# Final combine of the four expert outputs with the residual: new staging buffers, work split between the vector and tensor engines, and stores from the residual tile

A Trainium2 kernel in raw Bass, reviewed for correctness before it was run.

## The reference

~~~python
import numpy as np
import jax
import jax.numpy as jnp
def _softmax(x, axis=-1):
    return jax.nn.softmax(x, axis=axis)
def _gelu(x):
    return jax.nn.gelu(x, approximate=True)
def _silu(x):
    return jax.nn.silu(x)
def _sigmoid(x):
    return jax.nn.sigmoid(x)
def _layernorm(x, axis=-1, eps=1e-05):
    m = jnp.mean(x, axis=axis, keepdims=True)
    v = jnp.var(x, axis=axis, keepdims=True)
    return (x - m) / jnp.sqrt(v + eps)
def _scatter_add(tgt, idx, src, axis=0):
    return tgt.at[idx].add(src)
def _segment_sum(src, seg, n):
    return jax.ops.segment_sum(src, seg, n)
kernel_name = 'mk_xattn_ffn_d1_seqx_r8_9e6e47'
def setup_inputs(seed: int=0):
    np.random.seed(seed)
    _w = jnp.asarray
    def _rec_inputs():
        import jax
        import jax.numpy as jnp
        _rk = jax.random.key(seed)
        x = -0.0002928 + 1 * jax.random.normal(jax.random.fold_in(_rk, 1), (16, 128, 256), jnp.float32)
        _lenS = 128 - jax.random.randint(jax.random.fold_in(_rk, 7), (16,), 0, max(1, 128 // 4) + 1, jnp.int32)
        _lenS2 = 128 - jax.random.randint(jax.random.fold_in(_rk, 8), (16,), 0, max(1, 128 // 4) + 1, jnp.int32)
        fside_S2_0 = -0.00337071 + 1.01897 * jax.random.normal(jax.random.fold_in(_rk, 11), (128,), jnp.float32)
        _ctx_2048P = jax.random.normal(jax.random.fold_in(_rk, 12), (16, 16, 256), jnp.float32)
        _ctx_2048c = jax.random.dirichlet(jax.random.fold_in(_rk, 512), 0.3 * jnp.ones((16,), jnp.float32), (16, 128))
        _ctx_2048t = jnp.einsum('bsk,bkd->bsd', _ctx_2048c, _ctx_2048P)
        _ctx_2048t = _ctx_2048t * jax.lax.rsqrt(jnp.mean(jnp.square(_ctx_2048t)) + 1e-12) * 0.953939
        ctx_2048 = 0.000675642 + 1.00031 * (_ctx_2048t + 0.3 * jax.random.normal(jax.random.fold_in(_rk, 612), (16, 128, 256), jnp.float32))
        return (x, fside_S2_0, ctx_2048)
    x, fside_S2_0, ctx_2048 = _rec_inputs()
    def _L0_xattn_setup():
        import jax, jax.numpy as jnp
        import numpy as np
        key = jax.random.key(seed)
        ks = jax.random.split(key, 5)
        B, D, L, NH = (2, 128, 256, 8)
        H = D // NH
        return {'v': jax.random.normal(ks[0], (B, D, L), jnp.float32), 'k': jax.random.normal(ks[1], (H, L), jnp.float32) * 0.1, 'bias': jax.random.normal(ks[2], (D,), jnp.float32), 'x1': jax.random.normal(ks[3], (B, D, L), jnp.float32), 'x2': jax.random.normal(ks[4], (B, D, L), jnp.float32), 'num_heads': NH}
    _L0_xattn_all = _L0_xattn_setup()
    _L0_xattn_in = {k: v for k, v in _L0_xattn_all.items() if k in ('k',)}
    del _L0_xattn_all
    def _L0_ffn_setup():
        import jax, jax.numpy as jnp
        import numpy as np
        DIM = 256
        INTER = 176
        E = 16
        TOPK = 4
        G = 4
        TOPK_G = 2
        N_SHARED = 2
        SHARED_INTER = N_SHARED * INTER
        ROUTE_SCALE = 1.0
        def _moe_forward(x, Wg, W1, W3, W2, Ws1, Ws3, Ws2):
            B, S, D = x.shape
            xt = x.reshape(-1, D)
            T = xt.shape[0]
            scores = jax.nn.softmax(xt @ Wg.T, axis=-1)
            sg = scores.reshape(T, G, E // G)
            group_scores = sg.max(axis=-1)
            gidx = jax.lax.top_k(group_scores, TOPK_G)[1]
            gmask = jax.nn.one_hot(gidx, G, dtype=jnp.float32).sum(axis=1) > 0
            masked = jnp.where(gmask[:, :, None], sg, -jnp.inf).reshape(T, E)
            topi = jax.lax.top_k(masked, TOPK)[1]
            weights = jnp.take_along_axis(scores, topi, axis=1) * ROUTE_SCALE
            combine = jnp.zeros((T, E), xt.dtype).at[jnp.arange(T)[:, None], topi].add(weights)
            h = jax.nn.silu(jnp.einsum('td,eid->eti', xt, W1)) * jnp.einsum('td,eid->eti', xt, W3)
            expert_out = jnp.einsum('eti,edi->etd', h, W2)
            y = jnp.einsum('etd,te->td', expert_out, combine)
            z = jax.nn.silu(xt @ Ws1.T) * (xt @ Ws3.T) @ Ws2.T
            return (y + z).reshape(B, S, D)
        key = jax.random.key(seed)
        ks = jax.random.split(key, 8)
        s = 0.02
        x = jax.random.normal(ks[0], (1, 256, DIM), dtype=jnp.float32)
        Wg = jax.random.normal(ks[1], (E, DIM), dtype=jnp.float32) * s
        W1 = jax.random.normal(ks[2], (E, INTER, DIM), dtype=jnp.float32) * s
        W3 = jax.random.normal(ks[3], (E, INTER, DIM), dtype=jnp.float32) * s
        W2 = jax.random.normal(ks[4], (E, DIM, INTER), dtype=jnp.float32) * s
        Ws1 = jax.random.normal(ks[5], (SHARED_INTER, DIM), dtype=jnp.float32) * s
        Ws3 = jax.random.normal(ks[6], (SHARED_INTER, DIM), dtype=jnp.float32) * s
        Ws2 = jax.random.normal(ks[7], (DIM, SHARED_INTER), dtype=jnp.float32) * s
        return {'x': x, 'Wg': Wg, 'W1': W1, 'W3': W3, 'W2': W2, 'Ws1': Ws1, 'Ws3': Ws3, 'Ws2': Ws2}
    _L0_ffn_all = _L0_ffn_setup()
    _L0_ffn_in = {k: v for k, v in _L0_ffn_all.items() if k in ('Wg', 'W1', 'W3', 'W2', 'Ws1', 'Ws3', 'Ws2')}
    del _L0_ffn_all
    return {'x': x, 'fside_S2_0': fside_S2_0, 'ctx_2048': ctx_2048, 'L0_xattn_k': _L0_xattn_in['k'], 'L0_ffn_Wg': _L0_ffn_in['Wg'], 'L0_ffn_W1': _L0_ffn_in['W1'], 'L0_ffn_W3': _L0_ffn_in['W3'], 'L0_ffn_W2': _L0_ffn_in['W2'], 'L0_ffn_Ws1': _L0_ffn_in['Ws1'], 'L0_ffn_Ws3': _L0_ffn_in['Ws3'], 'L0_ffn_Ws2': _L0_ffn_in['Ws2']}
def reference(x, fside_S2_0, ctx_2048, L0_xattn_k, L0_ffn_Wg, L0_ffn_W1, L0_ffn_W3, L0_ffn_W2, L0_ffn_Ws1, L0_ffn_Ws3, L0_ffn_Ws2):
    import jax
    import jax.numpy as jnp
    def _L0_xattn_ref(v, k, bias, x1, x2, num_heads):
        import jax, jax.numpy as jnp
        import numpy as np
        B, D, L = v.shape
        H = D // num_heads
        fft_size = 2 * L
        vr = v.reshape(B, H, num_heads, L)
        x1r = x1.reshape(B, H, num_heads, L)
        x2r = x2.reshape(B, H, num_heads, L)
        kv = vr[:, :, :, None, :] * x2r[:, :, None, :, :]
        k_f = jnp.fft.rfft(k.astype(jnp.float32), n=fft_size)
        y = jnp.fft.irfft(jnp.fft.rfft(kv, n=fft_size) * k_f[None, :, None, None, :], n=fft_size)[..., :L]
        skip = bias.astype(jnp.float32).reshape(H, num_heads)[None, :, :, None, None]
        y = y + kv * skip
        out = jnp.einsum('bhijl,bhil->bhjl', y, x1r)
        return out.reshape(B, D, L)
    def _L0_ffn_ref(x, Wg, W1, W3, W2, Ws1, Ws3, Ws2):
        import jax, jax.numpy as jnp
        import numpy as np
        DIM = 256
        INTER = 176
        E = 16
        TOPK = 4
        G = 4
        TOPK_G = 2
        N_SHARED = 2
        SHARED_INTER = N_SHARED * INTER
        ROUTE_SCALE = 1.0
        def _moe_forward(x, Wg, W1, W3, W2, Ws1, Ws3, Ws2):
            B, S, D = x.shape
            xt = x.reshape(-1, D)
            T = xt.shape[0]
            scores = jax.nn.softmax(xt @ Wg.T, axis=-1)
            sg = scores.reshape(T, G, E // G)
            group_scores = sg.max(axis=-1)
            gidx = jax.lax.top_k(group_scores, TOPK_G)[1]
            gmask = jax.nn.one_hot(gidx, G, dtype=jnp.float32).sum(axis=1) > 0
            masked = jnp.where(gmask[:, :, None], sg, -jnp.inf).reshape(T, E)
            topi = jax.lax.top_k(masked, TOPK)[1]
            weights = jnp.take_along_axis(scores, topi, axis=1) * ROUTE_SCALE
            combine = jnp.zeros((T, E), xt.dtype).at[jnp.arange(T)[:, None], topi].add(weights)
            h = jax.nn.silu(jnp.einsum('td,eid->eti', xt, W1)) * jnp.einsum('td,eid->eti', xt, W3)
            expert_out = jnp.einsum('eti,edi->etd', h, W2)
            y = jnp.einsum('etd,te->td', expert_out, combine)
            z = jax.nn.silu(xt @ Ws1.T) * (xt @ Ws3.T) @ Ws2.T
            return (y + z).reshape(B, S, D)
        return _moe_forward(x, Wg, W1, W3, W2, Ws1, Ws3, Ws2)
    x = x + _L0_xattn_ref(_layernorm(x, axis=-1), L0_xattn_k, fside_S2_0, ctx_2048, ctx_2048, 8)
    x = x + _L0_ffn_ref(_layernorm(x, axis=-1), L0_ffn_Wg, L0_ffn_W1, L0_ffn_W3, L0_ffn_W2, L0_ffn_Ws1, L0_ffn_Ws3, L0_ffn_Ws2)
    return x
_drawn_inputs = setup_inputs
def setup_inputs(seed=0):
    import zlib
    import numpy as np
    out = dict(_drawn_inputs(seed))
    spreads = {}
    factors = {'L0_ffn_Wg': 8.0,
     'L0_ffn_W1': 8.0,
     'L0_ffn_W3': 8.0,
     'L0_ffn_W2': 8.0,
     'L0_ffn_Ws1': 8.0,
     'L0_ffn_Ws3': 8.0,
     'L0_ffn_Ws2': 8.0}
    for name, (base, spread) in spreads.items():
        noise = np.random.default_rng([zlib.crc32(name.encode()), seed]).standard_normal(out[name].shape)
        drawn = base * np.exp(spread * noise) if base else spread * noise
        out[name] = jnp.asarray(drawn.astype(out[name].dtype))
    for name, factor in factors.items():
        out[name] = (out[name] * factor).astype(out[name].dtype)
    return out
~~~

## The kernel before

This version passed the check below.

Parts that the change does not touch are left out, as marked.

~~~python
from contextlib import ExitStack
import numpy as np
import concourse.bass as bass
from concourse import mybir
ALU = mybir.AluOpType
ACT = mybir.ActivationFunctionType
AX_X = mybir.AxisListType.X
F32 = mybir.dt.float32
BF16 = mybir.dt.bfloat16
I32 = mybir.dt.int32
U32 = mybir.dt.uint32
P = 128
B, D, L = 16, 128, 256
H, C = 16, 8
HH = H // 2
UNITS = B * D // P
LB = L // P
KV = HH * P
EPS = 1e-5
E, TOPK, G = 16, 4, 4
GE = E // G
TOP_G = 2
INTER = 176
HI = INTER // 2
NSH = 2
TOK = B * D
REGION = TOK + P
TILES = TOK * TOPK // P + E
ROW = L + 2 * E
SW = NSH * INTER
CHUNKS = tuple((c, min(P, SW - c)) for c in range(0, SW, P))
GT = 4
GROUPS = UNITS // GT
TB = GT
BATCHES = UNITS // TB
ROUTE0 = 6
KEEP_WARM = 16
LATE = 4
EARLY = 7
FIN = 8
DEPTH = 4
def build(nc, x_d, ctx_d, ctxt_d, ctxr_d, k_d, bias_d, wg_d, w13_d, w2_d, ws13_d, ws2_d, out_d):
    kpad_d = nc.dram_tensor("kpad_scratch", (H, 3 * P), F32, kind="Internal").ap()
    rows_d = nc.dram_tensor("rows_scratch", ((E + 1) * REGION, ROW), F32, kind="Internal").ap()
    y_d = nc.dram_tensor("y_scratch", (TOPK * TOK + 2 * E * P, L), F32, kind="Internal").ap()
    with ExitStack() as ctx:
        def sb(name, shape, dt=F32):
            return ctx.enter_context(nc.sbuf_tensor(name, shape, dt))
        def sem(name):
            return ctx.enter_context(nc.semaphore(name))
        heads_ps = [ctx.enter_context(nc.psum_tensor(f"heads{i}", [P, 1024], F32)) for i in range(2)]
        bank = [heads_ps[i // 2][:, i % 2 * 512:(i % 2 + 1) * 512] for i in range(4)]
        bank += [ctx.enter_context(nc.psum_tensor(f"bank{i}", [P, 512], F32)) for i in range(4, 8)]
        w13 = sb("w13", [P, E, LB, 2 * INTER])
        ws13 = sb("ws13", [P, LB, 2, SW])
        ws2 = sb("ws2", [P, len(CHUNKS), L])
        w2 = sb("w2", [HI, E, 2, L])
        wg = sb("wg", [P, LB, E])
# ... lines 59 to 101 left out
        NE = TB * E
        SMALL = 192
        ROUTING = 18 * NE + SMALL
        tmp = [late[:, 0:ROUTING], late[:, ROUTING:2 * ROUTING], late[:, 0:ROUTING], wide_rep[:, 0:ROUTING]]
        wide_m = kv_flat[0:1, 2048:2048 + TILES * E].rearrange("p (t e) -> p t e", e=E)
        meta = kv_flat[0:1, 2048 + TILES * E:2048 + TILES * (E + 6)].rearrange("p (i t) -> p i t", i=6)
        tf = toep[:].rearrange("p h l -> p (h l)")
        cut = [0]
        def carve(n):
            cut[0] += n
            return tf[:, cut[0] - n:cut[0]]
        xg = [carve(ROW) for _ in range(DEPTH)]
        x_tr = [carve(L).rearrange("p (b n) -> p b n", b=LB) for _ in range(2)]
        act1 = [carve(INTER) for _ in range(2)]
        hid = [carve(INTER) for _ in range(2)]
        hid_tr = [carve(2 * P)[0:HI, :].rearrange("p (b n) -> p b n", b=2) for _ in range(2)]
        y_sb = [carve(L) for _ in range(DEPTH)]
        gate_c = [carve(2) for _ in range(DEPTH)]
        act_s = [kv_flat[:, 3 * GT * P:4 * GT * P], prod[:, 0, 0:2, :].rearrange("p h l -> p (h l)")]
        hid_s = [mem.rearrange("p (c n) -> p c n", c=len(CHUNKS))
                 for mem in (wide_rep[:, 2560:2560 + 3 * GT * P], kv_flat[:, 0:3 * GT * P])]
        dest_i = [sb(f"dest_i{i}", [P, 1], I32) for i in range(DEPTH)]
        fin = [mem[:, TOPK * L * i:TOPK * L * (i + 1)].rearrange("p (k l) -> p k l", k=TOPK)
               for mem in (wide_rep,
                           xn_tr_all[:].rearrange("p u b n -> p (u b n)")) for i in range(FIN // 2)]
        fin_a, fin_b, fin_o = ([kv_flat[:, (3 * i + n) * L:(3 * i + n + 1) * L] for i in range(DEPTH)]
                               for n in range(3))
        y_ps = [mem[:, :].rearrange("p (h l) -> p h l", l=L) for mem in heads_ps]
        o_ps = bank[4][:, 0:L]
        g_ps = bank[5][:, 0:L]
        tr_ps = bank[6][:, 0:L].rearrange("p (b n) -> p b n", b=LB)
        xn_ps = bank[7][:, 0:L].rearrange("p (b n) -> p b n", b=LB)
        logit_ps = bank[7][:, 256:256 + E]
        rank_ps = [bank[i][:, at:at + NE].rearrange("p (t e) -> p t e", e=E) for i, at in
                   ((5, 256), (5, 256), (6, 0), (6, NE))]
        count_ps = bank[6][:, 256:256 + UNITS * E].rearrange("p (t e) -> p t e", e=E)
        up_ps = [bank[i][:, 0:2 * INTER] for i in (0, 1)]
        ht_ps = [bank[i][0:HI, 0:2 * P].rearrange("p (b n) -> p b n", b=2) for i in (2, 3)]
        dn_ps = [bank[i][:, 0:L] for i in (4, 5)]
        xt_ps = [bank[i][:, 0:L].rearrange("p (b n) -> p b n", b=LB) for i in (6, 7)]
        wait_taken = sem("wait_taken")
        k_in, k_zero, toep_in = sem("k_in"), sem("k_zero"), [sem(f"toep_in{n}") for n in range(4)]
        bias_in, wg_in, wsh_in, w_in = sem("bias_in"), sem("wg_in"), sem("wsh_in"), sem("w_in")
        x_in = [sem(f"x_in{n}") for n in range(5)]
        ctr_in, cn_in, cr_in = ([sem(f"{n}{q}") for q in range(2)] for n in ("ctx_tr_in", "ctx_n_in", "ctx_rep_in"))
# ... lines 147 to 151 left out
        conv_done, prod_ready, even_done, sum_done = sem("conv_done"), sem("prod_ready"), sem("even_done"), sem("sum_done")
        g_done, skip_ready, xa_ready, resid_ready = sem("g_done"), sem("skip_ready"), sem("xa_ready"), sem("resid_ready")
        m2, q2, e2, p2, b2 = sem("mean2"), sem("square2"), sem("vareps2"), sem("rstd2"), sem("shift2")
        row_ready, xt_done, xnt_all = sem("row_ready"), sem("xt_done"), sem("xnt_all")
        logits_done, logits_ready = sem("logits_done"), sem("logits_ready")
        r = sem("route_step")
        counted, pad_ready = sem("counted"), sem("pad_ready")
        mx_sub, exp_done, sel_ready, rank_done, slots_ready, map_ready = (
            sem("mx_sub"), sem("exp_done"), sem("sel_ready"), sem("rank_done"), sem("slots_ready"), sem("map_ready"))
        scattered, padded = sem("scattered"), sem("padded")
        s_up, s_silu, s_hid, s_down = sem("shared_up"), sem("shared_silu"), sem("shared_hid"), sem("shared_down")
        rows_in = [sem(f"rows_in{b}") for b in range(DEPTH)]
        xtr_ps, xtr_ready, up_done, silu_done, hid_ready, ht_done, htr_ready, dn_done = (
            sem("xtr_ps"), sem("xtr_ready"), sem("up_done"), sem("silu_done"), sem("hid_ready"), sem("ht_done"),
            sem("htr_ready"), sem("dn_done"))
        gate_ready, dest_ready, z_added, y_ready = sem("gate_ready"), sem("dest_ready"), sem("z_added"), sem("y_ready")
        tail_in = [sem(f"tail_in{b}") for b in range(DEPTH)]
        y_sent = [sem(f"y_sent{b}") for b in range(DEPTH)]
        fin_in = [sem(f"fin_in{b}") for b in range(FIN)]
        fa, fb, fc, fo = sem("fin_a"), sem("fin_b"), sem("fin_c"), sem("fin_o")
        out_sent = [sem(f"out_sent{b}") for b in range(DEPTH)]
        block = ctx.enter_context(nc.Block())
        def v_forward(q):
            part = v[:, q, :]
            return bass.AP(part.tensor, part.offset + P - 1, [list(part.ap[0]), [P, LB], [-1, P]])
        def at_least(eng, s, n):
            if isinstance(n, int) and n <= 0:
                return
            eng.wait_ge(s, n)
        def part(eng):
            eng.sem_inc(wait_taken, 1)
        def routed(eng, step):
            for t in range(2 * DEPTH):
                step(t, t % DEPTH, t // DEPTH)
            with eng.Fori(2, TILES // DEPTH - 1) as it:
                for b in range(DEPTH):
                    step(it * DEPTH + b, b, it)
            for b in range(DEPTH):
                step(TILES - DEPTH + b, b, TILES // DEPTH - 1)
        def tail_tile(t):
            return isinstance(t, int) and t > TILES - DEPTH
        C_IDENT, C_SUM, C_BLOCKS, C_ALL = 4, 5, 8, 19
        @block.sync
        def _(sp):
            def load_x(lo, hi, landed):
                sp.dma_start(resid[:, lo:hi, :], x_d[lo:hi].rearrange("u p l -> p u l")).then_inc(landed, 16)
            def load_tr(u):
                if u >= 2:
# ... lines 200 to 206 left out
            def load_rep(u):
                if u >= 2:
                    sp.wait_ge(prod_ready, (u - 1) * 2)
                src = ctxr_d[u].unsqueeze(1).to_broadcast([2 * C, C, HH * L])
                sp.dma_start(ctx_rep[:, u % 2, :, :].rearrange("p h l -> p (h l)"), src).then_inc(cr_in[u % 2], 16)
            def load_expert(e, landed):
                sp.dma_start(w13[:, bass.ds(e, 1), :, :].rearrange("p a b n -> p (a b n)"),
# ... lines 214 to 257 left out
            with sp.Fori(0, E) as e:
                at = sp.value_load(pad_at[0:1, bass.ds(e, 1)], min_val=0, max_val=E * REGION)
                sp.dma_start(rows_d[bass.ds(at, P)], pad_row[:, 0, :]).then_inc(padded, 16)
            sp.dma_start(rows_d[E * REGION:E * REGION + P], pad_row[:, 1, :]).then_inc(padded, 16)
            sp.wait_ge(map_ready, 1)
            sp.wait_ge(padded, 16 * (E + 1))
            sp.wait_ge(scattered, 16 * UNITS * TOPK)
            def gather(t, b, before):
                if tail_tile(t):
                    at = sp.value_load(tile_row[0:1, t:t + 1], min_val=0, max_val=E * REGION)
                    sp.dma_start(rows[:, b, :], rows_d[bass.ds(at, P)]).then_inc(tail_in[b], 16)
                    return
                if not (isinstance(t, int) and t < DEPTH):
                    sp.wait_ge(xtr_ps, t - (DEPTH - 1))
                    sp.wait_ge(dest_ready, t - (DEPTH - 1))
                at = sp.value_load(tile_row[0:1, bass.ds(t, 1)], min_val=0, max_val=E * REGION)
                sp.dma_start(xg[b], rows_d[bass.ds(at, P)]).then_inc(rows_in[b], 16)
            routed(sp, gather)
            sends = [sp.value_load(tile_row[0:1, TILES + b:TILES + b + 1], min_val=16 * (TOPK * UNITS // DEPTH),
                                   max_val=16 * (TILES // DEPTH)) for b in range(DEPTH)]
            for b in range(DEPTH):
                sp.wait_ge(y_sent[b], sends[b])
            y_v = y_d[0:TOPK * TOK].rearrange("(k n) l -> n k l", k=TOPK)
            def final(u):
                if u >= FIN:
                    sp.wait_ge(fa, u - FIN + 1)
                    sp.wait_ge(fb, u - FIN + 1)
                sp.dma_start(fin[u % FIN], y_v[u * P:(u + 1) * P]).then_inc(fin_in[u % FIN], 16)
            def store(u):
                sp.wait_ge(fo, u + 1)
                sp.dma_start(out_d[u], fin_o[u % DEPTH]).then_inc(out_sent[u % DEPTH], 16)
            for u in range(FIN):
                sp.wait_ge(y_ready, TILES - 8 + u)
                final(u)
            for u in range(FIN, UNITS):
                final(u)
                store(u - FIN)
            for u in range(UNITS - FIN, UNITS):
                store(u)
            for b in range(DEPTH):
                sp.wait_ge(out_sent[b], 16 * (UNITS // DEPTH))
                sp.wait_ge(y_sent[b], 16 * (TILES // DEPTH))
        @block.scalar
        def _(act):
            def moments(x, ln, u, m, sq, e):
                nc.scalar.activation(spread[:], x, ACT.Identity, scale=-1.0 / L, accum_out=ln[:, u, 0:1]).then_inc(m, 1)
                act.wait_ge(m, u + 1)
                nc.scalar.activation(spread[:], x, ACT.Square, bias=ln[:, u, 0:1], accum_out=ln[:, u, 1:2]
                                     ).then_inc(sq, 1)
                act.wait_ge(sq, u + 1)
                nc.scalar.activation(ln[:, u, 2:3], ln[:, u, 1:2], ACT.Identity, scale=1.0 / L, bias=eps[:]
                                     ).then_inc(e, 1)
            def moments1(u):
                act.wait_ge(x_in[0 if u < 2 else 1 if u < 4 else u // 4 + 1], 16)
                moments(resid[:, u, :], ln1, u, m1, q1, e1)
            def moments2(u):
                act.wait_ge(resid_ready, u + 1)
                moments(resid[:, u, :], ln2, u, m2, q2, e2)
            def shift1(u):
                act.wait_ge(p1, u + 1)
                nc.scalar.activation(ln1[:, u, 4:5], ln1[:, u, 0:1], ACT.Identity, scale=ln1[:, u, 3:4]).then_inc(b1, 1)
            def shift2(u):
                act.wait_ge(p2, u + 1)
                nc.scalar.activation(ln2[:, u, 4:5], ln2[:, u, 0:1], ACT.Identity, scale=ln2[:, u, 3:4]).then_inc(b2, 1)
            def norm1(u):
                act.wait_ge(b1, u + 1)
                if u >= 2:
                    act.wait_ge(vt_ps, u - 1)
                    act.wait_ge(vc_ready, u - 1)
                nc.scalar.activation(v_forward(u % 2), resid[:, u, :].rearrange("p (b n) -> p b n", b=LB), ACT.Identity,
                                     bias=ln1[:, u, 4:5], scale=ln1[:, u, 3:4]).then_inc(v_ready, 1)
            def norm2(u):
                act.wait_ge(b2, u + 1)
                nc.scalar.activation(rows[:, u, 0:L], resid[:, u, :], ACT.Identity,
                                     bias=ln2[:, u, 4:5], scale=ln2[:, u, 3:4]).then_inc(row_ready, 1)
            def copy_xn(u):
                act.wait_ge(xt_done, u + 1)
                nc.scalar.activation(xn_tr_all[:, u, :, :], xn_ps, ACT.Copy).then_inc(xnt_all, 1)
            def copy_logits(u):
                act.wait_ge(logits_done, u + 1)
                nc.scalar.activation(logits[:, u, :], logit_ps, ACT.Copy).then_inc(logits_ready, 1)
            def exponentials(b):
                act.wait_ge(mx_sub, b + 1)
                nc.scalar.activation(tmp[b][:, NE:2 * NE], tmp[b][:, 0:NE], ACT.Exp).then_inc(exp_done, 1)
            act.wait_ge(const, C_IDENT)
            moments1(0)
            moments1(1)
# ... lines 345 to 364 left out
            def src_tr(w, p):
                if not (isinstance(w, int) and w < 2):
                    act.wait_ge(up_done, w - 1)
                act.wait_ge(xtr_ps, w + 1)
                nc.scalar.activation(x_tr[p], xt_ps[p], ACT.Copy).then_inc(xtr_ready, 1)
            def silu(w, p):
                act.wait_ge(up_done, w + 1)
                if not (isinstance(w, int) and w < 2):
                    act.wait_ge(hid_ready, w - 1)
                nc.scalar.activation(act1[p], up_ps[p][:, 0:INTER], ACT.Silu).then_inc(silu_done, 1)
            def store_y(t, p, b, before):
                act.wait_ge(dn_done, t + 1)
                at_least(act, y_sent[b], before * 16)
                nc.scalar.activation(y_sb[b], dn_ps[p], ACT.Copy).then_inc(y_ready, 1)
            def silu_shared(s):
                rows_c = CHUNKS[s % len(CHUNKS)][1]
                act.wait_ge(s_up, s + 1)
                if s >= 2:
                    act.wait_ge(s_hid, s - 1)
                nc.scalar.activation(act_s[s % 2][0:rows_c, :], bank[2 * (s % 2)][0:rows_c, :], ACT.Silu
                                     ).then_inc(s_silu, 1)
            act.wait_ge(sum_done, UNITS)
            shift2(UNITS - 2)
            norm2(UNITS - 2)
# ... lines 389 to 396 left out
            copy_xn(UNITS - 1)
            silu_shared(2)
            copy_logits(UNITS - 1)
            exponentials(BATCHES - 1)
            nc.scalar.preload_act_table(ACT.Silu)
            for s in range(3, GROUPS * len(CHUNKS)):
                silu_shared(s)
            src_tr(0, 0)
            def routed_step(t, b, before):
                p = b % 2
                silu(t, p)
                if not (isinstance(t, int) and t == TILES - 1):
                    src_tr(t + 1, 1 - p)
                if not (isinstance(t, int) and t < 2):
                    store_y(t - 2, p, (b - 2) % DEPTH, before if b >= 2 else before - 1)
            routed(act, routed_step)
            store_y(TILES - 2, 0, DEPTH - 2, TILES // DEPTH - 1)
            store_y(TILES - 1, 1, DEPTH - 1, TILES // DEPTH - 1)
        @block.gpsimd
        def _(pool):
            n = [0]
            def done(ins):
                n[0] += 1
                ins.then_inc(const, 1)
                pool.wait_ge(const, n[0])
            nc.gpsimd.memset(zeros, 0.0).then_inc(k_zero, 1)
            done(nc.gpsimd.memset(neg_half[:], -0.5))
            done(nc.gpsimd.memset(eps[:], EPS))
            done(nc.gpsimd.memset(ident[:], 0.0))
            done(nc.gpsimd.affine_select(out=ident[:], in_=ident[:], compare_op=ALU.not_equal, fill=1.0, base=0,
                                         pattern=[[-1, P]], channel_multiplier=1))
            done(nc.gpsimd.memset(sum_i[:], 0.0))
            done(nc.gpsimd.memset(blocks[:], 1.0))
            bv = blocks[:].rearrange("p (n j) -> p n j", j=C)
            done(nc.gpsimd.affine_select(out=bv, in_=bv, compare_op=ALU.is_ge, fill=0.0, base=0,
                                         pattern=[[-C, P // C], [0, C]], channel_multiplier=1))
            done(nc.gpsimd.affine_select(out=bv, in_=bv, compare_op=ALU.is_ge, fill=0.0, base=C - 1,
                                         pattern=[[C, P // C], [0, C]], channel_multiplier=-1))
            def rstd1(u):
                pool.wait_ge(e1, u + 1)
                nc.gpsimd.tensor_tensor(ln1[:, u, 3:4], ln1[:, u, 2:3], neg_half[:], ALU.pow).then_inc(p1, 1)
            def rstd2(u):
                pool.wait_ge(e2, u + 1)
                nc.gpsimd.tensor_tensor(ln2[:, u, 3:4], ln2[:, u, 2:3], neg_half[:], ALU.pow).then_inc(p2, 1)
            def v_ctx(u):
                pool.wait_ge(v_ready, u + 1)
                if u >= 2:
                    pool.wait_ge(g_done, u - 1)
                pool.wait_ge(cn_in[u % 2], 16 * (u // 2 + 1))
                nc.gpsimd.tensor_tensor(vc[:, u % 2, :].rearrange("p (b n) -> p b n", b=LB), v_forward(u % 2),
                                        ctx_n[:, u % 2, :].rearrange("p (b n) -> p b n", b=LB), ALU.mult
                                        ).then_inc(vc_ready, 1)
            def x_work(u):
                pool.wait_ge(xa_ready, u + 1)
                pool.wait_ge(skip_ready, u + 1)
                nc.gpsimd.tensor_tensor(resid[:, u, :], resid[:, u, :], skip[:, u % 2, :], ALU.add
                                        ).then_inc(resid_ready, 1)
            def scatter(u, choices):
                pool.wait_ge(slots_ready, u // TB + 1)
                pool.wait_ge(row_ready, u + 1)
                for k in choices:
                    pool.indirect_dma_start(
                        rows_d, bass.IndirectOffsetOnAxis(ap=slot_i[:, u, k:k + 1].bitcast(U32), axis=0),
                        rows[:, u, :], None).then_inc(scattered, 16)
            def routing_constants():
                done(nc.gpsimd.memset(ones[:], 1.0))
# ... lines 463 to 491 left out
                if w >= 0:
                    scatter(w, (2, 3))
                if u >= 1:
                    rstd2(u - 1)
            x_work(UNITS - 1)
            rstd2(UNITS - 1)
            for u in range(UNITS - ROUTE0 - TB, UNITS):
                scatter(u, range(TOPK))
            def send(t, b):
                pool.wait_ge(y_ready, t + 1)
                pool.wait_ge(dest_ready, t + 1)
                part(pool)
                pool.indirect_dma_start(
                    y_d, bass.IndirectOffsetOnAxis(ap=dest_i[b][:, 0:1].bitcast(U32), axis=0),
                    y_sb[b], None).then_inc(y_sent[b], 16)
            with pool.Fori(0, TILES // DEPTH) as it:
                for b in range(DEPTH):
                    send(it * DEPTH + b, b)
            pool.wait_ge(z_added, UNITS)
            for u in range(UNITS):
                pool.wait_ge(fin_in[u % FIN], 16 * (u // FIN + 1))
                if u >= DEPTH:
                    pool.wait_ge(fo, u - DEPTH + 1)
                nc.gpsimd.tensor_tensor(fin_b[u % DEPTH], fin[u % FIN][:, 3, :], resid[:, u, :],
                                        ALU.add).then_inc(fb, 1)
        @block.vector
        def _(dve):
            def kv_blocks(u):
                dve.wait_ge(ctr_in[u % 2], 16 * (u // 2 + 1))
                dve.wait_ge(vt_ps, u + 1)
                if u >= 2:
                    dve.wait_ge(conv_done, 2 * (u - 1))
                nc.vector.tensor_tensor(
                    kv[:, u % 2, :, :].rearrange("p b (g i j) -> p (b g) i j", i=C, j=C),
                    tr_ps.rearrange("p b (g i) -> p (b g) i", i=C).unsqueeze(3).to_broadcast([P, LB * 2 * HH, C, C]),
                    ctx_tr[:, u % 2, :, :].rearrange("p b (g j) -> p (b g) j", j=C).unsqueeze(2)
                    .to_broadcast([P, LB * 2 * HH, C, C]), ALU.mult).then_inc(kv_ready, 1)
            def product(u, par):
                dve.wait_ge(conv_done, 2 * u + par + 1)
                if par == 0:
                    dve.wait_ge(cr_in[u % 2], 16 * (u // 2 + 1))
                if u >= 1:
                    dve.wait_ge(sum_done if par else even_done, u)
                nc.vector.tensor_tensor(prod[:, par, :, :], y_ps[par], ctx_rep[:, u % 2, par::2, :],
                                        ALU.mult).then_inc(prod_ready, 1)
            def add_x(u):
                dve.wait_ge(sum_done, u + 1)
                nc.vector.tensor_tensor(resid[:, u, :], o_ps, resid[:, u, :], ALU.add).then_inc(xa_ready, 1)
            def skip_term(u):
                dve.wait_ge(g_done, u + 1)
# ... lines 542 to 559 left out
            def tgg(b, i):
                return flat(b, i).rearrange("p (t g o) -> p t g o", g=G, o=G)
            def small(b, at, width):
                return tmp[b][:, 10 * NE + at:10 * NE + at + width]
            def onehot(b):
# ... lines 565 to 644 left out
            def rows_per_expert():
                dve.wait_ge(counted, 1)
                then(nc.vector.tensor_reduce(cnt, count_ps[0:1].rearrange("p t e -> p e t"), AX_X, ALU.add))
                nc.vector.tensor_tensor(pad_at[:], cnt, io_reg[0:1, :], ALU.add).then_inc(pad_ready, 1)
            def tiles_per_expert():
                jj = wide_m[:, 0:E, :]
# ... lines 651 to 730 left out
            def hidden_shared(s):
# ... lines 732 to 736 left out
                nc.vector.tensor_tensor(hid_s[g % 2][0:rows_c, c, :], act_s[s % 2][0:rows_c, :],
                                        bank[2 * (s % 2) + 1][0:rows_c, :], ALU.mult).then_inc(s_hid, 1)
            def add_z(u):
                dve.wait_ge(s_down, u + 1)
                nc.vector.tensor_tensor(resid[:, u, :], dn_ps[u % 2], resid[:, u, :], ALU.add).then_inc(z_added, 1)
            def take(t, b, before):
                if tail_tile(t):
# ... lines 744 to 800 left out
            hidden_shared(10)
            add_z(10)
            add_z(11)
            first_rows()
            last_send()
            tile_experts()
            hidden_shared(11)
            add_z(12)
            add_z(13)
            add_z(14)
            add_z(15)
            def routed_step(t, b, before):
                take(t, b, before)
                if not (isinstance(t, int) and t == 0):
                    copy_h(t - 1, 1 - b % 2)
                hidden(t, b % 2, b)
            routed(dve, routed_step)
            copy_h(TILES - 1, 1)
            for u in range(UNITS):
                b = u % DEPTH
                dve.wait_ge(fin_in[u % FIN], 16 * (u // FIN + 1))
                nc.vector.tensor_tensor(fin_a[b], fin[u % FIN][:, 0, :], fin[u % FIN][:, 1, :], ALU.add).then_inc(fc, 1)
                dve.wait_ge(fc, u + 1)
                nc.vector.tensor_tensor(fin_a[b], fin_a[b], fin[u % FIN][:, 2, :], ALU.add).then_inc(fa, 1)
                dve.wait_ge(fa, u + 1)
                dve.wait_ge(fb, u + 1)
                if u >= DEPTH:
                    dve.wait_ge(out_sent[b], 16 * (u // DEPTH))
                nc.vector.tensor_tensor(fin_o[b], fin_a[b], fin_b[b], ALU.add).then_inc(fo, 1)
        @block.tensor
        def _(pe):
            def transpose_v(u):
                pe.wait_ge(v_ready, u + 1)
                if u >= 1:
                    pe.wait_ge(kv_ready, u)
                for blk in range(LB):
                    last = nc.tensor.transpose(tr_ps[:, blk, :], v[:, u % 2, blk * P:(blk + 1) * P], ident[:])
                last.then_inc(vt_ps, 1)
            def convolve(u, par):
                q = u % 2
                if par == 0:
                    if u < 2:
                        pe.wait_ge(toep_in[2 * q], 16)
                        pe.wait_ge(toep_in[2 * q + 1], 16)
                    pe.wait_ge(kv_ready, u + 1)
                if u >= 1:
                    pe.wait_ge(prod_ready, 2 * u - 1 + par)
                for i in range(HH // 2):
# ... lines 849 to 851 left out
                    last = nc.tensor.matmul(y_ps[par][:, i, P:], kv[:, q, 1, h * P:(h + 1) * P],
                                            toep[:, q * HH + h, 0:P], start=False, stop=True)
                last.then_inc(conv_done, 1)
            def sums(u, par):
                if u == 0:
# ... lines 857 to 860 left out
                for c in range(4):
                    last = nc.tensor.matmul(bank[4][32 * c:32 * c + 32, 0:L], sum_i[:, par, :],
                                            prod[:, par, c, :], start=par == 0, stop=par == 1)
                last.then_inc(sum_done if par else even_done, 1)
            def skip_sum(u):
                if u == 0:
                    pe.wait_ge(skipw_ready, 2)
                pe.wait_ge(vc_ready, u + 1)
                if u >= 1:
                    pe.wait_ge(skip_ready, u)
                nc.tensor.matmul(g_ps, skip_w[:, u % 2, :], vc[:, u % 2, :], start=True, stop=True).then_inc(g_done, 1)
            def transpose_xn(u):
                pe.wait_ge(row_ready, u + 1)
# ... lines 874 to 876 left out
                for blk in range(LB):
                    last = nc.tensor.transpose(xn_ps[:, blk, :], rows[:, u, blk * P:(blk + 1) * P], ident[:])
                last.then_inc(xt_done, 1)
            def router(u):
                if u == 0:
                    pe.wait_ge(wg_in, 16)
                pe.wait_ge(xnt_all, u + 1)
                for blk in range(LB):
                    last = nc.tensor.matmul(logit_ps, xn_tr_all[:, u, blk, :], wg[:, blk, :],
                                            start=blk == 0, stop=blk == LB - 1)
                last.then_inc(logits_done, 1)
            def ranks(b):
                lo, hi = b * TB, (b + 1) * TB
# ... lines 890 to 895 left out
                for t in range(hi - 1):
                    to = max(t + 1, lo)
                    last = nc.tensor.matmul(rank_ps[b][:, to - lo:, :], ones[:],
                                            sel_bf[:, t:t + 1, :].to_broadcast([P, hi - to, E]),
                                            start=False, stop=t == hi - 2)
                last.then_inc(rank_done, 1)
            pe.wait_ge(const, C_IDENT)
            transpose_v(0)
# ... lines 904 to 919 left out
            def up(t, p, b):
                pe.reg_load(expert_of[b], tile_e[0:1, bass.ds(t, 1)])
                e = pe.snap(expert_of[b], min_val=0, max_val=E - 1)
                if not (isinstance(t, int) and t < 2):
                    pe.wait_ge(hid_ready, t - 1)
                pe.wait_ge(xtr_ready, t + 1)
                for blk in range(LB):
                    last = nc.tensor.matmul(up_ps[p], x_tr[p][:, blk, :],
                                            w13[:, bass.ds(e, 1), blk, :].rearrange("p a n -> p (a n)"),
                                            start=blk == 0, stop=blk == LB - 1)
                last.then_inc(up_done, 1)
            def turn_h(w, p):
                pe.wait_ge(hid_ready, w + 1)
                if not (isinstance(w, int) and w < 2):
                    pe.wait_ge(htr_ready, w - 1)
                for c in range(2):
                    last = nc.tensor.transpose(ht_ps[p][:, c, :], hid[p][:, c * HI:(c + 1) * HI], ident[:])
                last.then_inc(ht_done, 1)
            def turn_x(t, p, b, before):
                if tail_tile(t):
# ... lines 940 to 944 left out
                if not (isinstance(t, int) and t < 2):
                    pe.wait_ge(xtr_ready, t - 1)
                for blk in range(LB):
                    last = nc.tensor.transpose(xt_ps[p][:, blk, :], src[:, blk * P:(blk + 1) * P], ident[:])
                last.then_inc(xtr_ps, 1)
            def up_shared(s):
                g, c = divmod(s, len(CHUNKS))
# ... lines 952 to 955 left out
                for w in range(2):
                    for blk in range(LB):
                        last = nc.tensor.matmul(
                            bank[2 * (s % 2) + w][0:rows_c, :].rearrange("p (u n) -> p u n", u=GT),
                            ws13[:, blk, w, c0:c0 + rows_c], xn_tr_all[:, GT * g:GT * (g + 1), blk, :],
                            start=blk == 0, stop=blk == LB - 1)
                last.then_inc(s_up, 1)
            def down_shared(u):
                g, i = divmod(u, GT)
                pe.wait_ge(s_hid, len(CHUNKS) * (g + 1))
                if u >= 2:
                    pe.wait_ge(z_added, u - 1)
                for c, (_, rows_c) in enumerate(CHUNKS):
                    last = nc.tensor.matmul(dn_ps[u % 2], hid_s[g % 2][0:rows_c, c, i * P:(i + 1) * P],
                                            ws2[0:rows_c, c, :], start=c == 0, stop=c == len(CHUNKS) - 1)
                last.then_inc(s_down, 1)
            def down(t, p, b):
                e = pe.snap(expert_of[b], min_val=0, max_val=E - 1)
                if not (isinstance(t, int) and t < 2):
                    pe.wait_ge(y_ready, t - 1)
                pe.wait_ge(htr_ready, t + 1)
                for c in range(2):
                    last = nc.tensor.matmul(dn_ps[p], hid_tr[p][:, c, :],
                                            w2[:, bass.ds(e, 1), c, :].rearrange("p a n -> p (a n)"),
                                            start=c == 0, stop=c == 1)
                last.then_inc(dn_done, 1)
            sums(UNITS - 1, 1)
            pe.wait_ge(wsh_in, 48)
# ... lines 984 to 995 left out
            for s in range(4, GROUPS * len(CHUNKS) + 1):
# ... lines 997 to 1000 left out
                if s == 6:
                    ranks(3)
                    nc.tensor.matmul(count_ps, ones[:], sel_bf[:], start=True, stop=True).then_inc(counted, 1)
                if s < GROUPS * len(CHUNKS):
                    up_shared(s)
# ... lines 1006 to 1009 left out
            pe.wait_ge(logits_ready, UNITS)
            for _ in range(KEEP_WARM):
                nc.tensor.transpose(xt_ps[1][:, 0, :], ident[:], ident[:])
            turn_x(0, 0, 0, 0)
            pe.wait_ge(z_added, UNITS)
            def routed_step(t, b, before):
                p = b % 2
                up(t, p, b)
                if not (isinstance(t, int) and t == 0):
                    turn_h(t - 1, 1 - p)
                if not (isinstance(t, int) and t == TILES - 1):
                    turn_x(t + 1, 1 - p, (b + 1) % DEPTH, before + 1 if b == DEPTH - 1 else before)
                if not (isinstance(t, int) and t < 2):
                    down(t - 2, p, (b - 2) % DEPTH)
            routed(pe, routed_step)
            turn_h(TILES - 1, 1)
            down(TILES - 2, 0, DEPTH - 2)
            down(TILES - 1, 1, DEPTH - 1)
def kernel(x, fside_S2_0, ctx_2048, L0_xattn_k, L0_ffn_Wg, L0_ffn_W1, L0_ffn_W3, L0_ffn_W2, L0_ffn_Ws1, L0_ffn_Ws3,
           L0_ffn_Ws2):
    import concourse.bacc as bacc
    from concourse.bass_utils import run_bass_kernel_spmd
    def tiles(a):
        a = np.asarray(a).reshape(B // 2, 2, 2, HH, C, L).transpose(0, 2, 3, 1, 4, 5)
        return a.reshape(UNITS, P, L)
    ctx_u = tiles(ctx_2048)
    ctx_g = np.asarray(ctx_2048).reshape(B // 2, 2, 2, HH, C, L).transpose(0, 2, 1, 4, 3, 5)
    up_w = np.concatenate([np.asarray(L0_ffn_W1), np.asarray(L0_ffn_W3)], axis=1)
    up_s = np.stack([np.asarray(L0_ffn_Ws1), np.asarray(L0_ffn_Ws3)])
    arrays = {
        "x_in": tiles(x),
        "ctx_in": ctx_u,
        "ctxt_in": ctx_u.reshape(UNITS, P, LB, P)[:, :, :, ::-1].transpose(0, 3, 2, 1).reshape(UNITS, P, L),
        "ctxr_in": ctx_g.reshape(UNITS, 2 * C, HH * L),
        "k_in": L0_xattn_k,
        "bias_in": np.repeat(np.asarray(fside_S2_0).reshape(2, HH, 1, C), 2, axis=2).reshape(2, P).T,
        "wg_in": np.asarray(L0_ffn_Wg).T.reshape(LB, P, E).transpose(1, 0, 2),
# ... lines 1047 to 1053 left out
    ins = [nc.dram_tensor(n, a.shape, mybir.dt.from_np(a.dtype), kind="ExternalInput").ap() for n, a in arrays.items()]
    out = nc.dram_tensor("out", (UNITS, P, L), F32, kind="ExternalOutput").ap()
# ... lines 1056 to 1060 left out
~~~

## The change

The tail adds each token's four expert rows to the residual and stores the result. The new version loads all sixteen units at once into memory that is dead by then. It splits the sums: ten units go in pairs through three wide VectorE additions, and six single units are summed in PSUM by identity matmuls and copied out by ScalarE. Results are written back over `resid` and stored from there, so the ring of eight input buffers, the GpSimd share and the pacing waits go away.

~~~diff
--- before.py
+++ after.py
@@ -36,9 +36,10 @@
 ROUTE0 = 6
 KEEP_WARM = 16
 LATE = 4
 EARLY = 7
-FIN = 8
+PAIRS = (0, 3, 6, 9, 12)
+SINGLES = (2, 5, 8, 11, 14, 15)
 DEPTH = 4
 def build(nc, x_d, ctx_d, ctxt_d, ctxr_d, k_d, bias_d, wg_d, w13_d, w2_d, ws13_d, ws2_d, out_d):
     kpad_d = nc.dram_tensor("kpad_scratch", (H, 3 * P), F32, kind="Internal").ap()
     rows_d = nc.dram_tensor("rows_scratch", ((E + 1) * REGION, ROW), F32, kind="Internal").ap()
@@ -120,13 +121,17 @@
         act_s = [kv_flat[:, 3 * GT * P:4 * GT * P], prod[:, 0, 0:2, :].rearrange("p h l -> p (h l)")]
         hid_s = [mem.rearrange("p (c n) -> p c n", c=len(CHUNKS))
                  for mem in (wide_rep[:, 2560:2560 + 3 * GT * P], kv_flat[:, 0:3 * GT * P])]
         dest_i = [sb(f"dest_i{i}", [P, 1], I32) for i in range(DEPTH)]
-        fin = [mem[:, TOPK * L * i:TOPK * L * (i + 1)].rearrange("p (k l) -> p k l", k=TOPK)
-               for mem in (wide_rep,
-                           xn_tr_all[:].rearrange("p u b n -> p (u b n)")) for i in range(FIN // 2)]
-        fin_a, fin_b, fin_o = ([kv_flat[:, (3 * i + n) * L:(3 * i + n + 1) * L] for i in range(DEPTH)]
-                               for n in range(3))
+        def fin_in_memory(mem, at, n):
+            return mem[:, at:at + n * TOPK * L].rearrange("p (u k l) -> p u k l", u=n, k=TOPK)
+        rep_mem, tr_mem = ctx_rep[:].rearrange("p q h l -> p (q h l)"), xn_tr_all[:].rearrange("p u b n -> p (u b n)")
+        prod_mem, rows_mem = prod[:].rearrange("p g h l -> p (g h l)"), rows[:].rearrange("p u r -> p (u r)")
+        fin2 = [fin_in_memory(mem, at * 2 * TOPK * L, 2)
+                for mem, at in ((rep_mem, 0), (rep_mem, 1), (tr_mem, 0), (tr_mem, 1), (kv_flat, 0))]
+        fin1 = [fin_in_memory(mem, at, 1)[:, 0]
+                for mem, at in ((kv_flat, 2 * TOPK * L), (kv_flat, 3 * TOPK * L), (prod_mem, 0), (prod_mem, TOPK * L),
+                                (rows_mem, DEPTH * ROW), (rows_mem, DEPTH * ROW + TOPK * L))]
         y_ps = [mem[:, :].rearrange("p (h l) -> p h l", l=L) for mem in heads_ps]
         o_ps = bank[4][:, 0:L]
         g_ps = bank[5][:, 0:L]
         tr_ps = bank[6][:, 0:L].rearrange("p (b n) -> p b n", b=LB)
@@ -166,11 +171,12 @@
             sem("htr_ready"), sem("dn_done"))
         gate_ready, dest_ready, z_added, y_ready = sem("gate_ready"), sem("dest_ready"), sem("z_added"), sem("y_ready")
         tail_in = [sem(f"tail_in{b}") for b in range(DEPTH)]
         y_sent = [sem(f"y_sent{b}") for b in range(DEPTH)]
-        fin_in = [sem(f"fin_in{b}") for b in range(FIN)]
-        fa, fb, fc, fo = sem("fin_a"), sem("fin_b"), sem("fin_c"), sem("fin_o")
-        out_sent = [sem(f"out_sent{b}") for b in range(DEPTH)]
+        pair_in, single_in = ([sem(f"{n}_in{i}") for i in range(len(which))]
+                              for n, which in (("pair", PAIRS), ("single", SINGLES)))
+        fa, fb, fo, sum_ps, sum_out = sem("fin_a"), sem("fin_b"), sem("fin_o"), sem("sum_ps"), sem("sum_out")
+        out_sent = sem("out_sent")
         block = ctx.enter_context(nc.Block())
         def v_forward(q):
             part = v[:, q, :]
             return bass.AP(part.tensor, part.offset + P - 1, [list(part.ap[0]), [P, LB], [-1, P]])
@@ -277,26 +283,22 @@
                                    max_val=16 * (TILES // DEPTH)) for b in range(DEPTH)]
             for b in range(DEPTH):
                 sp.wait_ge(y_sent[b], sends[b])
             y_v = y_d[0:TOPK * TOK].rearrange("(k n) l -> n k l", k=TOPK)
-            def final(u):
-                if u >= FIN:
-                    sp.wait_ge(fa, u - FIN + 1)
-                    sp.wait_ge(fb, u - FIN + 1)
-                sp.dma_start(fin[u % FIN], y_v[u * P:(u + 1) * P]).then_inc(fin_in[u % FIN], 16)
-            def store(u):
-                sp.wait_ge(fo, u + 1)
-                sp.dma_start(out_d[u], fin_o[u % DEPTH]).then_inc(out_sent[u % DEPTH], 16)
-            for u in range(FIN):
-                sp.wait_ge(y_ready, TILES - 8 + u)
-                final(u)
-            for u in range(FIN, UNITS):
-                final(u)
-                store(u - FIN)
-            for u in range(UNITS - FIN, UNITS):
-                store(u)
+            for i, u in enumerate(SINGLES):
+                if i < len(PAIRS):
+                    for w in range(2):
+                        sp.dma_start(fin2[i][:, w], y_v[(PAIRS[i] + w) * P:(PAIRS[i] + w + 1) * P]).then_inc(pair_in[i], 16)
+                sp.dma_start(fin1[i], y_v[u * P:(u + 1) * P]).then_inc(single_in[i], 16)
+            for i, u in enumerate(SINGLES):
+                if i < len(PAIRS):
+                    sp.wait_ge(fo, i + 1)
+                    sp.dma_start(out_d[PAIRS[i]:PAIRS[i] + 2].rearrange("u p l -> p u l"),
+                                 resid[:, PAIRS[i]:PAIRS[i] + 2, :]).then_inc(out_sent, 16)
+                sp.wait_ge(sum_out, i + 1)
+                sp.dma_start(out_d[u], resid[:, u, :]).then_inc(out_sent, 16)
+            sp.wait_ge(out_sent, 16 * (len(PAIRS) + len(SINGLES)))
             for b in range(DEPTH):
-                sp.wait_ge(out_sent[b], 16 * (UNITS // DEPTH))
                 sp.wait_ge(y_sent[b], 16 * (TILES // DEPTH))
         @block.scalar
         def _(act):
             def moments(x, ln, u, m, sq, e):
@@ -411,8 +413,11 @@
                     store_y(t - 2, p, (b - 2) % DEPTH, before if b >= 2 else before - 1)
             routed(act, routed_step)
             store_y(TILES - 2, 0, DEPTH - 2, TILES // DEPTH - 1)
             store_y(TILES - 1, 1, DEPTH - 1, TILES // DEPTH - 1)
+            for i, u in enumerate(SINGLES):
+                act.wait_ge(sum_ps, i + 1)
+                nc.scalar.activation(resid[:, u, :], bank[6 + i % 2][:, 0:L], ACT.Copy).then_inc(sum_out, 1)
         @block.gpsimd
         def _(pool):
             n = [0]
             def done(ins):
@@ -506,15 +511,8 @@
                     y_sb[b], None).then_inc(y_sent[b], 16)
             with pool.Fori(0, TILES // DEPTH) as it:
                 for b in range(DEPTH):
                     send(it * DEPTH + b, b)
-            pool.wait_ge(z_added, UNITS)
-            for u in range(UNITS):
-                pool.wait_ge(fin_in[u % FIN], 16 * (u // FIN + 1))
-                if u >= DEPTH:
-                    pool.wait_ge(fo, u - DEPTH + 1)
-                nc.gpsimd.tensor_tensor(fin_b[u % DEPTH], fin[u % FIN][:, 3, :], resid[:, u, :],
-                                        ALU.add).then_inc(fb, 1)
         @block.vector
         def _(dve):
             def kv_blocks(u):
                 dve.wait_ge(ctr_in[u % 2], 16 * (u // 2 + 1))
@@ -815,19 +813,18 @@
                     copy_h(t - 1, 1 - b % 2)
                 hidden(t, b % 2, b)
             routed(dve, routed_step)
             copy_h(TILES - 1, 1)
-            for u in range(UNITS):
-                b = u % DEPTH
-                dve.wait_ge(fin_in[u % FIN], 16 * (u // FIN + 1))
-                nc.vector.tensor_tensor(fin_a[b], fin[u % FIN][:, 0, :], fin[u % FIN][:, 1, :], ALU.add).then_inc(fc, 1)
-                dve.wait_ge(fc, u + 1)
-                nc.vector.tensor_tensor(fin_a[b], fin_a[b], fin[u % FIN][:, 2, :], ALU.add).then_inc(fa, 1)
-                dve.wait_ge(fa, u + 1)
-                dve.wait_ge(fb, u + 1)
-                if u >= DEPTH:
-                    dve.wait_ge(out_sent[b], 16 * (u // DEPTH))
-                nc.vector.tensor_tensor(fin_o[b], fin_a[b], fin_b[b], ALU.add).then_inc(fo, 1)
+            for i, u in enumerate(PAIRS):
+                dve.wait_ge(pair_in[i], 32)
+                nc.vector.tensor_tensor(fin2[i][:, :, 0:2, :], fin2[i][:, :, 0:2, :], fin2[i][:, :, 2:4, :], ALU.add
+                                        ).then_inc(fa, 1)
+                dve.wait_ge(fa, i + 1)
+                nc.vector.tensor_tensor(fin2[i][:, :, 0, :], fin2[i][:, :, 0, :], fin2[i][:, :, 1, :], ALU.add
+                                        ).then_inc(fb, 1)
+                dve.wait_ge(fb, i + 1)
+                nc.vector.tensor_tensor(resid[:, u:u + 2, :], fin2[i][:, :, 0, :], resid[:, u:u + 2, :], ALU.add
+                                        ).then_inc(fo, 1)
         @block.tensor
         def _(pe):
             def transpose_v(u):
                 pe.wait_ge(v_ready, u + 1)
@@ -1024,8 +1021,18 @@
             routed(pe, routed_step)
             turn_h(TILES - 1, 1)
             down(TILES - 2, 0, DEPTH - 2)
             down(TILES - 1, 1, DEPTH - 1)
+            pe.wait_ge(xtr_ready, TILES)
+            for i, u in enumerate(SINGLES):
+                pe.wait_ge(single_in[i], 16)
+                if i >= 2:
+                    pe.wait_ge(sum_out, i - 1)
+                nc.tensor.matmul(bank[6 + i % 2][:, 0:L], ident[:], resid[:, u, :], start=True, stop=False)
+                for k in range(TOPK):
+                    last = nc.tensor.matmul(bank[6 + i % 2][:, 0:L], ident[:], fin1[i][:, k, :],
+                                            start=False, stop=k == TOPK - 1)
+                last.then_inc(sum_ps, 1)
 def kernel(x, fside_S2_0, ctx_2048, L0_xattn_k, L0_ffn_Wg, L0_ffn_W1, L0_ffn_W3, L0_ffn_W2, L0_ffn_Ws1, L0_ffn_Ws3,
            L0_ffn_Ws2):
     import concourse.bacc as bacc
     from concourse.bass_utils import run_bass_kernel_spmd
~~~

## The check

The check is the build for the chip, then a run in the instruction-level simulator with its race detector on. The run must end, and the outputs must be finite and agree with the reference within bounds. The ways it can end:

A. it passes
B. a data race: two accesses to the same memory (SBUF, PSUM or DRAM) that nothing orders, a PSUM bank conflict among them
C. a semaphore race: a wait that different increments can meet, or an increment or clear that is not ordered with a wait and can change what the wait sees
D. deadlock or hang: instructions wait on each other for ever, whether the build finds the cycle, the simulator stops, or the run times out
E. NaN or inf turns up in an output or on the way
F. wrong values: finite, but they differ from the reference by more than the check allows
G. a read of memory that was never written or still holds another tile's data, or an access out of bounds
H. the build refuses the kernel: no space, an operand or instruction that the hardware rules do not allow, or a check of the builder such as low-precision accumulation
I. the chip stops the program with an error

## The review, before the run

**Coverage.** `PAIRS` names units 0,1,3,4,6,7,9,10,12,13 and `SINGLES` names 2,5,8,11,14,15. Together they cover each of the sixteen units once.

**Staging memory.**
- A pair needs 2·4·256 = 2048 columns and a single needs 1024.
- `ctx_rep` (2·8·256) and `xn_tr_all` (16·2·128) hold 4096 columns each, which is two pairs each.
- `kv_flat` holds 4096: pair 4 at 0:2048 and singles at 2048:3072 and 3072:4096.
- `prod` (2·4·256) holds two singles.
- `rows_mem` is used at 1152:3200 of 4608. Tail tiles gather only into `rows[:, 1..3, :]`, which ends at column 1152, so dummy tiles still running do not overlap it.
- Per-tile buffers (`xg`, `hid`, `y_sb`) are carved from `toep`, which is not reused here.

**Earlier users of that memory.**
- The shared-expert buffers `hid_s` and `act_s` are finished before `pe.wait_ge(z_added, UNITS)`, which precedes the routed loop.
- SP's loads follow `sp.wait_ge(y_sent[b], sends[b])`, and each send depends on that loop through `dn_done` and `y_ready`.
- `rows` is the source of the scatters, and SP waited for `scattered` at 16·UNITS·TOPK.
- `wide_m` and `meta` (`kv_flat` 2048:3808, partition 0) are used while the tile map is built, before the routed steps. The stretch from 3072 up is newly overwritten. It is safe as long as `tile_e`, which PE still loads for dummy tiles, is a tensor of its own; its declaration is not shown.

**Loads from `y_d`.** Dropping `sp.wait_ge(y_ready, TILES - 8 + u)` removes pacing. Those waits never covered completion of the last sends; `sends` does. Dummy sends were already unordered with the first loads, and `y_d` has 2·E·P extra rows beyond the TOPK·TOK that are read.

**Semaphores.**
- `pair_in[i]` gets two DMAs of 16 and is waited at 32; `single_in[i]` gets 16.
- `out_sent` gets 5 + 6 = 11 DMAs and is waited once, at 176. No partial wait exists on these DMA semaphores.
- `fa`, `fb` and `fo` count to 5; `sum_ps` and `sum_out` count to 6. Each wait is i+1 in the producer's order, except PE's reuse wait `sum_out` ≥ i−1.

**PSUM banks 6 and 7.**
- Their last readers are ScalarE's `src_tr` copies. Those make 1 + 79 = 80 increments, and PE waits `pe.wait_ge(xtr_ready, TILES)`.
- Reuse at i ≥ 2 waits `sum_out` ≥ i−1, so copy i−2 is done. ScalarE reads one bank while PE writes the other.
- The first matmul has `start=True` and the four that follow accumulate. As the Trainium skill's PSUM page describes, the first clears the written bits of the bank, and no other group is open there. Each output is 256 fp32 columns, inside one bank.

**`resid`.**
- PE reads it after `z_added` = 16. ScalarE overwrites a single only after `sum_ps`, which sits on the last matmul of the group.
- VectorE's pair read of its own `add_z` result is ordered through `pair_in`, SP, `y_sent` and PE's `z_added` wait.
- The three dependent VectorE additions wait on `fa` and `fb`, which the Trainium skill's VectorE page requires for a same-engine read after write.
- Stores wait `fo` or `sum_out`.

**Shapes and numerics.** The widest VectorE operand has three free dimensions, as `kv_blocks` already has. The identity matmul is fp32 throughout if `prod` is fp32, which its use beside the fp32 `act_s[0]` suggests. Only the order of the sum changes. Every y row in the read range is written, so no NaN can pass through the zeros of `ident`.

**Deadlock.** SP issues all sixteen loads without waiting on the tail consumers. PE enters its tail after issuing every `down`, and no cycle follows.

**Least trusted place.** The first load now follows a register-valued wait directly, `sp.wait_ge(y_sent[b], sends[b])`. Previously a constant wait stood between. In `send`, GpSimd puts `part(pool)` between register waits and its indirect DMA, which hints at a builder restriction. Compute instructions take such waits directly, and nothing visible shows that an SP DMA cannot.

Chances: A 77%, B 7%, C 2%, D 2%, E 1%, F 2%, G 2%, H 6%, I 1%.

Forecast: A

## The result

The version passed the check. It also gave the right result on a Trainium2 chip.

## Why

The version passed the check and gave the right result on a chip. No run with a part left out is shown, so the slips below are readings of the code and were not run.

**Loads from `y_d`.** The old waits `sp.wait_ge(y_ready, TILES - 8 + u)` are gone. They counted ScalarE's copies into `y_sb`, not finished sends, so they never showed that the rows of the last sends had reached `y_d`. The line that does is kept: `sp.wait_ge(y_sent[b], sends[b])`, which stands before all sixteen units' loads. Waiting on `y_ready` alone would have left the loads unordered with sends in flight.

**Staging over live rows.** The last two single buffers start at `DEPTH * ROW`, column 1152 of `rows`, and end at 3200 of 4608. Tail tiles have t above 76, so 77 to 79 land in `rows[:, 1..3, :]`, which ends at 1152. `sends` may be as low as 16·16 = 256 per semaphore, while all sends give 320. The loads may therefore start while dummy tail tiles are still being worked. An offset of 0 would have put a load onto those rows with nothing ordering it.

**Other reused memory.** `kv_flat`, `prod`, `ctx_rep` and `xn_tr_all` served the attention, routing and shared-expert phases. PE passes `pe.wait_ge(z_added, UNITS)` before its routed loop, and no `y_sent` can rise before PE runs that loop's `down`. As far as the printed lines show, the chain from those readers to SP's loads is closed.

**Banks 6 and 7.** The last earlier reader is `src_tr`, which increments `xtr_ready` 1 + 79 = 80 times. PE waits for 80 in its tail with `pe.wait_ge(xtr_ready, TILES)`. It had already waited for 80 in `up` of tile 79, through `pe.wait_ge(xtr_ready, t + 1)`, so the tail wait repeats a closed order. The needed wait is `pe.wait_ge(sum_out, i - 1)`: at i = 2 it asks for the copy of i = 0, the previous user of bank 6. With `i - 2` there, PE could write bank 6 while ScalarE reads it.

**Accumulation.** Each single is one group: the `resid` matmul with `start=True`, then four with `start=False`, the last with `stop=True`. Only one group at a time is open in a bank, so no second start can clear its written bits. `sum_ps` sits on the last matmul, so ScalarE's overwrite of `resid[:, u, :]` cannot pass PE's read of it.

**Semaphore counts.** Both loads of a pair increment one semaphore and the wait is for the full 32. A wait for 16 could have been met by a mix of the two transfers. `out_sent` gets 11 increments of 16 and has one wait, at 176.

**VectorE chain.** Each later addition reads what the one before it wrote, and `dve.wait_ge(fa, i + 1)` and `dve.wait_ge(fb, i + 1)` stand between them.

**Not settled.** The declarations of `tile_e` and `tile_row`, and the destinations of dummy sends, are in lines left out; the clean race detector is the evidence there. Agreement within bounds does not show whether the fp32 identity sums equal the old additions bit for bit.

## On a chip

A simulator pass covers one model of the timing. By the Trainium skill's PSUM page, a real chip neither arbitrates nor stalls when two engines meet in one bank and quadrant, and it starts with written bits left by earlier work; in the new tail `sum_ps` and `sum_out` answer the first in the code, and `start=True` the second. The reported chip run was right, but how many runs it comprised is not shown.

## The review in hindsight

The forecast was right. The deciding step was the reading of the removed pacing: "Those waits never covered completion of the last sends; `sends` does." Together with the column count for `rows_mem` against tail tiles 77 to 79, it closed two places where the new early loads could have met unfinished work.

One small flaw is real. The review credits the order on banks 6 and 7 to `pe.wait_ge(xtr_ready, TILES)`. PE has already waited for 80 in `up` of tile 79, so that line is not what makes the reuse safe; the conclusion is unaffected.

The place named as least trusted, a register-valued wait directly before an SP DMA, was no obstacle: the kernel built and ran. `part(pool)` in `send` was only a hint, and the review said so and did not let it decide.

## What to carry to other kernels

When a change removes a wait, find what the wait counted and whether another wait already covers the completion that matters; a wait on a copy into a buffer says nothing of the DMA that sends it on. When loads move earlier into borrowed memory, list what may still be running at that moment and compare the exact column ranges. When two DMAs that can be in flight together share a semaphore, wait for their full sum, since a smaller count does not tell which has landed. When PSUM banks alternate, count which copy the wait at the first reuse asks for.
